# A change to a kernel

A Trainium2 kernel in raw Bass. Each change is traced through the code before it is run; then its result is given, and at the end why.

## The inputs

The reference program's inputs, by name, type and shape:

~~~text
x: float32 [4, 256, 128]
ctx_1024: float32 [4, 256, 128]
mask_BxS2_bf0: bool [4, 256]
L0_xattn_Wq: float32 [128, 128]
L0_xattn_bq: float32 [128]
L0_xattn_Wk: float32 [128, 128]
L0_xattn_bk: float32 [128]
L0_xattn_Wv: float32 [128, 128]
L0_xattn_bv: float32 [128]
L0_xattn_Wo: float32 [128, 128]
L0_xattn_bo: float32 [128]
L0_ffn_k0: bool [256, 512]
L0_ffn_k1: bool [512, 512]
L0_ffn_k2: bool [512, 128]
L0_ffn_s0: float32 []
L0_ffn_s1: float32 []
L0_ffn_s2: float32 []
~~~

## The kernel

This version passes the check below. Parts that the changes do not touch are left out, as marked.

~~~python
from contextlib import ExitStack
import concourse.bass as bass
from concourse import mybir
import numpy as np
ALU = mybir.AluOpType
ACT = mybir.ActivationFunctionType
AX = mybir.AxisListType
F32 = mybir.dt.float32
BF16 = mybir.dt.bfloat16
F16 = mybir.dt.float16
U8 = mybir.dt.uint8
P = 128
B, T, C = 4, 256, 128
H, HD = 16, 8
NB = T // P
FH = 512
KC = FH // P
EPS = 1e-5
PARTS = 3
SLOTS = 8
EXTRA = SLOTS - 1
MASKF = PARTS
SROWS = SLOTS * HD
PAIRS = H // 2
G = 4
NG = B * H // G
GPB = H // G
VW = 32
LNS = 2.0 ** 11
S0S = 2.0 ** -4
S1S = 2.0 ** -9
OUTS = 16.0
RINGED = ("T", "Q", "K", "V", "M", "N1", "N1b", "N2", "N3", "N4", "Fa", "Fb", "Ga", "Gb", "O")
POST = [dict(N1=0, N1b=1, N2=3, N3=5, N3x=5, N4=9, Fa=12, Fb=13, Ga=18, Ga2=19, Gb=22, Gb2=23, O=27)] * (B - 1) + \
       [dict(N1=0, N1b=0, N2=2, N3=4, N3x=4, N4=6, Fa=8, Fb=8, Ga=10, Ga2=10, Gb=11, Gb2=11, O=13)]
LATER = {
    "act": dict(N4=1, Fa=1, Fb=1, Ga2=1, Gb2=1, X1=0, X3=0),
    "dve": dict(Q=1, K=1, V=1, N1=1, N1b=1, N3=1, N3x=3, N4=2, Fa=2, Fb=2, Ga2=1, Gb2=1, O=1),
    "pool": dict(N3=2),
}
MLAG = 3
SPLIT1 = 0
PREP2, PREP3 = 2, 9
LOADS = ((0, 2), (0,), (0, 4), (0, 4))
WARM = 10
LAG = 12
PVLAG = 1
S1N, S2N, MN, PN = 2, 2, 3, 8
def program(nc, d):
    heads = B * H
    side = {}
    def at(step, *task):
        side.setdefault(step, []).append(task)
    for b in range(B):
        first = (-1, -1, PREP2, PREP3)[b]
        for kind, dt in dict(T=0, Q=2, K=3, V=4, X0=5, X1=6, X2=7, X3=8, X4=9, Y=11).items():
            at(first if b == 0 or (b == 1 and dt < 5) else dt - 5 + SPLIT1 if b == 1 else first + dt, kind, b)
        for c in range(len(LOADS[b])):
            end = 2 * (LOADS[b] + (PAIRS,))[c + 1]
            at(-1 if b == 0 else SPLIT1 + 7 if b == 1 else H * (b - 2) + end + LAG + 1, "Z", (b, c))
    for b in range(B):
        s = H * (b + 1) + LAG + PVLAG + 1
        for kind, dt in POST[b].items():
            at(s + dt, kind, b)
    at(4, "keep", 0)
    for n, what in enumerate(("w1", "w1", "w1", "w1", "w2", "xb", "xb", "xb", "xb")):
        at(5 + 2 * n, what, min(n, n - 5) if what == "xb" else n)
    for g in range(NG):
        at(G * g + G + MLAG, "M", g)
    steps = sorted(x for x in side if x >= 0)
    def tasks_at(engine, step):
        if step == -1:
            return side[-1]
        return [(kind, b) for s in range(step + 1) for kind, b in side.get(s, [])
                if s + LATER.get(engine, {}).get(kind, 0) == step]
    last_step = max(max(steps) + 3, heads + LAG + PVLAG + 1)
    order = [t for s in range(-1, last_step + 1) for t in side.get(s, []) if t[0] in RINGED]
    slot_of, before, last, used = {}, {}, {}, {}
# ... lines 79 to 81 left out
        before[t] = order[last[k]] if k in last else "maxima" if k >= MN else None
        slot_of[t] = (k, used.get(k, 0))
        last[k], used[k] = n, used.get(k, 0) + 1
    with ExitStack() as ctx:
        def sb(name, shape, dt):
            return ctx.enter_context(nc.sbuf_tensor(name, shape, dt))
        def sem(name):
            return ctx.enter_context(nc.semaphore(name))
        s1 = [ctx.enter_context(nc.psum_tensor(f"s1_{i}", [P, 512], F32)) for i in range(S1N)]
        s2 = [ctx.enter_context(nc.psum_tensor(f"s2_{i}", [P, 512], F32)) for i in range(S2N)]
        pv = ctx.enter_context(nc.psum_tensor("pv", [P, 512], F32))
        misc = [ctx.enter_context(nc.psum_tensor(f"misc{i}", [P, 512], F32)) for i in range(MN)] + s1
        x_sb = sb("x_sb", [P, B, NB, C], F32)
        c_sb = sb("c_sb", [P, B, NB, C], F32)
        wqk = sb("wqk", [P, 4 * C], F32)
        wq, wk = wqk[:, 0:2 * C], wqk[:, 2 * C:4 * C]
        wvo = sb("wvo", [P, 2 * C], F32)
        wv, wo = wvo[:, 0:C], wvo[:, C:2 * C]
        small = sb("small", [P, 3 * C + 4 + 3], F32)
        ident, bvb, bob = (small[:, i * C:(i + 1) * C] for i in range(3))
        qkbias, sc = small[:, 3 * C:3 * C + 4], small[:, 3 * C + 4:3 * C + 7]
        identb = sb("identb", [P, P], BF16)
        rot = sb("rot", [P, 4, T], F32)
        mask8 = sb("mask8", [B, T], U8)
        maskb = sb("maskb", [B, T], BF16)
        maskT = sb("maskT", [P, B, NB], U8)
        k0 = sb("k0", [P, 2, FH], U8)
        k1 = sb("k1", [P, KC, FH], U8)
        k2 = sb("k2", [P, KC, C], U8)
        sgn = sb("sgn", [P, 8], F32)
        w0d = sb("w0d", [P, 2, FH], F32)
        w0 = sb("w0", [P, FH], F16)
# ... lines 114 to 120 left out
        rs1 = sb("rs1", [P, B * NB], F32)
        xn = sb("xn", [P, B, NB, C], F32)
        xb = sb("xb", [P, B, NB, C], F32)
        xcT = sb("xcT", [P, B, 2, T], F32)
        rca = sb("rca", [P, B, 2, T], F32)
        rcb = sb("rcb", [P, B, 2, T], F32)
        rq, rr = rca, rcb
        parts = sb("parts", [P, B, 2, PARTS, T], BF16)
        warm = sb("warm", [P, 512], BF16)
        qz = sb("qz", [P, 2, H, T], BF16)
        ks = sb("ks", [P, B, PAIRS, T], BF16)
        va = sb("va", [P, B, NB, H, VW], F32)
        pt = sb("pt", [P, PN, NB, T], F32)
        mx = sb("mx", [P, NG, NB, G], F32)
        mr = sb("mr", [P, NG, 2, NB, G], F32)
        mh = sb("mh", [P, NG, NB, G, PARTS], BF16)
        mT = sb("mT", [2 * PARTS, NG, 2, T], BF16)
        attU = sb("attU", [P, 2, GPB, T], F32)
        rden = sb("rden", [P, B, NB, H], F32)
# ... lines 140 to 144 left out
        ve2 = sb("ve2", [P, B * NB], F32)
        rs2 = sb("rs2", [P, B * NB], F32)
        ln2 = sb("ln2", [P, B, NB, C], F32)
        lnh = sb("lnh", [P, 2, T], F16)
        lnl = sb("lnl", [P, 2, T], F16)
        r1h = sb("r1h", [P, 2, KC, T], F16)
        r1l = sb("r1l", [P, 2, KC, T], F16)
        r2h = sb("r2h", [P, 2, KC, T], F16)
        r2l = sb("r2l", [P, 2, KC, T], F16)
        o_sb = sb("o_sb", [P, B, NB, C], F32)
        x_first, x_rest, c_first, c_rest = (sem(n) for n in ("x_first", "x_rest", "c_first", "c_rest"))
        x_in = [x_first] + [x_rest] * (B - 1)
        c_in = [c_first] + [c_rest] * (B - 1)
        small_in, identb_in, wqk_in, wvo_in, rot_in = (
            sem(n) for n in ("small_in", "identb_in", "wqk_in", "wvo_in", "rot_in"))
        mask_in, maskT_in, k0_in, k1_in, k2_in = (sem(n) for n in ("mask_in", "maskT_in", "k0_in", "k1_in", "k2_in"))
        extra_out, mask_out, ones_in = sem("extra_out"), sem("mask_out"), sem("ones_in")
        parts_out = [sem(f"parts_out{b}") for b in range(B)]
        stack_in = [[sem(f"stack_in{b}_{c}") for c in range(len(LOADS[b]))] for b in range(B)]
        shift_in = [sem(f"shift_in{g}") for g in range(NG)]
        out_done = sem("out_done")
        misc_full = [sem(f"misc_full{i}") for i in range(MN + S1N)]
        names = ("half_set", "va_set", "keep_done", "warm_set", "qz_even_set", "qz_odd_set", "maskb_done", "stats1", "aggr1", "var1", "rstd1", "xn_done", "xb_done",
                 "xcT_done", "rc_done", "va_done",
                 "sgn_step", "w0_step", "w0_done", "w1_done", "w2_done", "alpha_step",
                 "s1_full", "max_done", "m_step", "mparts_done", "mT_done", "s2_full", "exp_done",
                 "pv_full", "attU_done", "rden_done", "att_done", "attT_done", "x1_done", "stats2", "aggr2",
                 "var2", "pow2", "rstd2", "ln2_done", "lnh_done", "lnl_done", "r1h_done", "r1l_done", "r2h_done",
                 "r2l_done", "o_done")
        S = {n: sem(n) for n in names}
        split_q0, split_k0 = sem("split_q0"), sem("split_k0")
        split_done = [(split_q0, split_k0)] + [(x, x) for x in (sem(f"split{b}") for b in range(1, B))]
        sm = lambda n: S[n]
        block = ctx.enter_context(nc.Block())
        @block.sync
        def _(sp):
            sp.dma_start(x_sb[:, 0], d["x"][0].rearrange("(n p) c -> p n c", p=P)).then_inc(x_first, 16)
            sp.dma_start(wqk[:], d["wqk"]).then_inc(wqk_in, 16)
            tail = "b (n p) c -> p (b n) c"
            sp.dma_start(x_sb[:, 1:].rearrange("p b n c -> p (b n) c"), d["x"][1:].rearrange(tail, p=P)).then_inc(x_rest, 16)
            sp.dma_start(rot[:], d["rot"]).then_inc(rot_in, 16)
            sp.dma_start(mask8[:], d["mask"]).then_inc(mask_in, 16)
            sp.dma_start(d["scr"][:, :, :, EXTRA].rearrange("b i p t -> b (i p) t"),
                         d["extra"].unsqueeze(0).to_broadcast([B, 2 * P, T])).then_inc(extra_out, 16)
            sp.dma_start(wvo[:], d["wvo"]).then_inc(wvo_in, 16)
            sp.dma_start(c_sb[:, 1:].rearrange("p b n c -> p (b n) c"), d["ctx"][1:].rearrange(tail, p=P)).then_inc(c_rest, 16)
            sp.dma_start(identb[:], d["identb"]).then_inc(identb_in, 16)
            sp.dma_start(k0[:], d["k0"].rearrange("(i p) f -> p i f", p=P)).then_inc(k0_in, 16)
            sp.dma_start(maskT[:], d["maskT"]).then_inc(maskT_in, 16)
            sp.wait_ge(sm("maskb_done"), 1)
            sp.wait_ge(extra_out, 16)
            sp.dma_start(d["scr"][:, 1, :, EXTRA].rearrange("b (j e) t -> e b j t", e=2 * HD)[MASKF],
                         maskb[:].unsqueeze(1).to_broadcast([B, PAIRS, T])).then_inc(mask_out, 16)
            sp.wait_ge(sm("qz_odd_set"), 1)
            r = SLOTS * MASKF + EXTRA
            sp.dma_start(qz[r:r + 1].rearrange("p w (j e) t -> p (w j) e t", e=2)[:, :, 1],
                         d["extra"][MASKF:MASKF + 1].unsqueeze(1).to_broadcast([1, 2 * PAIRS, T])).then_inc(ones_in, 16)
            def split_part(i, b, part):
                sp.wait_ge(split_done[b][i], (2, 4, 5)[part])
            def store_parts(b):
                q, k = d["scr"][b, 0], d["scr"][b, 1]
                split_part(1, b, 0)
                sp.dma_start(k[:, 0:3], parts[:, b, 1, 0:1].to_broadcast([P, 3, T])).then_inc(parts_out[b], 16)
                split_part(0, b, 0)
                sp.dma_start(q[:, 6:7], parts[:, b, 0, 0:1]).then_inc(parts_out[b], 16)
                split_part(1, b, 1)
                sp.dma_start(k[:, 3:6], parts[:, b, 1, 1:2].to_broadcast([P, 3, T])).then_inc(parts_out[b], 16)
                split_part(1, b, 2)
                sp.dma_start(k[:, 6:7], parts[:, b, 1, 2:3]).then_inc(parts_out[b], 16)
                split_part(0, b, 2)
                sp.dma_start(q[:, 0:6].rearrange("p (m s) t -> p m (s t)", m=2),
                             parts[:, b, 0].rearrange("p s t -> p (s t)").unsqueeze(1).to_broadcast([P, 2, 3 * T]))\
                    .then_inc(parts_out[b], 16)
            def load_stacks(b, c):
                q, k = d["scr"][b, 0], d["scr"][b, 1]
                js = slice(LOADS[b][c], (LOADS[b] + (PAIRS,))[c + 1])
                if b == 0 and c == 0:
                    sp.wait_ge(mask_out, 16)
                    sp.wait_ge(sm("qz_even_set"), 1)
                    sp.wait_ge(sm("qz_odd_set"), 1)
                sp.wait_ge(parts_out[b], 5 * 16)
                sp.dma_start(ks[:, b, js], k.rearrange("(j e) s t -> (e s) j t", e=2 * HD)[:, js]).then_inc(stack_in[b][c], 16)
                if b >= 2:
                    sp.wait_ge(sm("s2_full"), H * (b - 2) + 2 * js.stop)
# ... lines 229 to 234 left out
            def shift(g):
                b, h0 = divmod(G * g, H)
                sp.wait_ge(sm("mT_done"), g + 1)
                for par in range(2):
                    r = SROWS * par + EXTRA
                    sp.dma_start(qz[r:r + SLOTS * (PARTS - 1) + 1:SLOTS, b % 2, h0 + par:h0 + G:2],
                                 mT[PARTS * par:PARTS * (par + 1), g]).then_inc(shift_in[g], 16)
            def store(b):
                sp.wait_ge(sm("o_done"), b + 1)
                sp.dma_start(d["out"][b].rearrange("(n p) c -> p n c", p=P), o_sb[:, b]).then_inc(out_done, 16)
            for s in range(-1, last_step + 1):
                for t in side.get(s, []):
# ... lines 247 to 259 left out
        def split(eng, b, i, step):
            done = split_done[b][i % 2]
            of = slice(0, 2) if i == 2 else slice(i, i + 1)
            r, rest = rq[:, b, of], rr[:, b, of]
            part = [parts[:, b, of, k] for k in range(PARTS)]
            copy = eng.copy if eng is nc.scalar else eng.tensor_copy if eng is nc.vector else None
            if step == 0:
                eng.wait_ge(sm("rc_done"), 4 * b + (4 if i == 2 else 2 * i + 2))
                ins = eng.tensor_tensor(r, rca[:, b, of], rcb[:, b, of], ALU.add)
            else:
                eng.wait_ge(done, step)
                if step == 1:
                    ins = copy(part[0], r)
                if step == 2:
                    ins = eng.tensor_tensor(rest, r, part[0], ALU.subtract)
                if step == 3:
                    ins = copy(part[1], rest)
                if step == 4:
                    ins = eng.tensor_tensor(part[2], rest, part[1], ALU.subtract)
            ins.then_inc(done, 1)
        @block.tensor
        def _(pe):
            def bank(task):
                k, _ = slot_of[task]
                return misc[k], misc_full[k]
# ... lines 285 to 300 left out
            def T_(b):
                pe.wait_ge(sm("xn_done"), b + 1)
                pe.wait_ge(c_in[b], 16)
                if b == 0:
                    pe.wait_ge(small_in, 16)
                ps, full = claim(("T", b))
                for n in range(NB):
                    pe.transpose(ps[:, n * P:(n + 1) * P], xn[:, b, n], ident[:])
                for n in range(NB):
                    mm = pe.transpose(ps[:, T + n * P:T + (n + 1) * P], c_sb[:, b, n], ident[:])
                mm.then_inc(full, 1)
            def QK_(b, kind):
                pe.wait_ge(sm("xcT_done"), b + 1)
                if b == 0 and kind == "Q":
                    pe.wait_ge(wqk_in, 16)
                ps, full = claim((kind, b))
                w, i = (wq, 0) if kind == "Q" else (wk, 1)
                for r in range(2):
                    mm = pe.matmul(ps[:, r * T:(r + 1) * T], w[:, r * C:(r + 1) * C], xcT[:, b, i], start=True, stop=True)
                mm.then_inc(full, 1)
            def V_(b):
                if b == 0:
                    pe.wait_ge(wvo_in, 16)
                ps, full = claim(("V", b))
                for n in range(NB):
                    mm = pe.matmul(ps[:, n * C:(n + 1) * C], xcT[:, b, 1, n * P:(n + 1) * P], wv[:], start=True, stop=True)
                mm.then_inc(full, 1)
            def M_(g):
                pe.wait_ge(sm("mparts_done"), g + 1)
                ps, full = claim(("M", g))
                out = ps[:].bitcast(BF16)
                if g == 0:
                    pe.wait_ge(identb_in, 16)
                for m in range(2):
                    for n in range(NB):
                        at_ = (m * NB + n) * P
                        mm = pe.transpose(out[0:2 * PARTS, at_:at_ + P],
                                          mh[:, g, n, 2 * m:2 * m + 2].rearrange("p g k -> p (g k)"), identb[:])
                mm.then_inc(full, 1)
            def score_max(i):
                b, h = divmod(i, H)
                if i == 0:
                    pe.wait_ge(ones_in, 16)
                if h % 2 == 0 and h // 2 in LOADS[b]:
                    pe.wait_ge(stack_in[b][LOADS[b].index(h // 2)], 3 * 16)
                if i >= S1N:
                    pe.wait_ge(sm("max_done"), i - S1N + 1)
                for n in range(NB):
                    mm = pe.matmul(s1[i % S1N][:, n * T:(n + 1) * T], qz[:, b % 2, h, n * P:(n + 1) * P],
                                   ks[:, b, h // 2], start=True, stop=True)
                mm.then_inc(sm("s1_full"), 1)
            def score_exp(i):
                b, h = divmod(i, H)
                if i % G == 0:
                    pe.wait_ge(shift_in[i // G], 2 * 16)
                if i >= S2N:
                    pe.wait_ge(sm("exp_done"), i - S2N + 1)
                for n in range(NB):
                    mm = pe.matmul(s2[i % S2N][:, n * T:(n + 1) * T], ks[:, b, h // 2, n * P:(n + 1) * P],
                                   qz[:, b % 2, h], start=True, stop=True)
                mm.then_inc(sm("s2_full"), 1)
            def values(g, n):
                b, h0 = divmod(G * g, H)
                if n == 0:
                    pe.wait_ge(sm("exp_done"), G * (g + 1))
                    pe.wait_ge(sm("va_done"), NB * (b + 1))
                    if g == 0:
                        pe.wait_ge(sm("va_set"), 1)
# ... lines 369 to 374 left out
                if n == NB - 1:
                    mm.then_inc(sm("pv_full"), 1)
            def N1_(b, n):
                pe.wait_ge(sm("attU_done"), GPB * (b + 1))
                ps, full = claim(("N1" if n == 0 else "N1b", b))
                for q in range(GPB):
                    mm = pe.transpose(ps[:, q * P:(q + 1) * P], attU[:, b % 2, q, n * P:(n + 1) * P], ident[:])
                mm.then_inc(full, 1)
            def N2_(b):
                ps, full = claim(("N2", b))
                for n in range(NB):
                    pe.wait_ge(sm("att_done"), NB * b + n + 1)
                    mm = pe.transpose(ps[:, n * P:(n + 1) * P], att[:, b, n], ident[:])
                mm.then_inc(full, 1)
            def N3_(b):
                pe.wait_ge(sm("attT_done"), b + 1)
                ps, full = claim(("N3", b))
                for n in range(NB):
                    mm = pe.matmul(ps[:, n * C:(n + 1) * C], attT[:, b, n * P:(n + 1) * P], wo[:], start=True, stop=True)
                mm.then_inc(full, 1)
            def N4_(b):
                ps, full = claim(("N4", b))
                for n in range(NB):
                    pe.wait_ge(sm("ln2_done"), NB * b + n + 1)
                    mm = pe.transpose(ps[:, n * P:(n + 1) * P], ln2[:, b, n], ident[:])
                mm.then_inc(full, 1)
            def F_(b, f):
                if b == 0 and f == 0:
                    pe.wait_ge(sm("w0_done"), 1)
                ps, full = claim(("Fa" if f == 0 else "Fb", b))
                for o in range(2):
                    w = w0[:, (2 * f + o) * P:(2 * f + o + 1) * P]
                    for part, done in ((lnh, "lnh_done"), (lnl, "lnl_done")):
                        pe.wait_ge(sm(done), b + 1)
                        mm = pe.matmul(ps[:, o * T:(o + 1) * T], w, part[:, b % 2], start=part is lnh, stop=part is lnl)
                mm.then_inc(full, 1)
            def G_(b, f, o):
                kind = ("Ga", "Gb")[f]
# ... lines 413 to 421 left out
                if o == 1:
                    mm.then_inc(full, 1)
            def O_(b):
                if b == 0:
                    pe.wait_ge(sm("w2_done"), 1)
                ps, full = claim(("O", b))
                for n in range(NB):
                    for part, done in ((r2h, "r2h_done"), (r2l, "r2l_done")):
                        for k in range(KC):
                            pe.wait_ge(sm(done), 2 * b + k // 2 + 1)
                            mm = pe.matmul(ps[:, n * C:(n + 1) * C], part[:, b % 2, k, n * P:(n + 1) * P], w2[:, k],
                                           start=(part is r2h and k == 0), stop=(part is r2l and k == KC - 1))
                mm.then_inc(full, 1)
            tasks = {"T": T_, "Q": lambda b: QK_(b, "Q"), "K": lambda b: QK_(b, "K"), "V": V_, "M": M_,
                     "N1": lambda b: N1_(b, 0), "N1b": lambda b: N1_(b, 1), "N2": N2_, "N3": N3_, "N4": N4_,
                     "Fa": lambda b: F_(b, 0), "Fb": lambda b: F_(b, 1), "Ga": lambda b: G_(b, 0, 0),
                     "Ga2": lambda b: G_(b, 0, 1), "Gb": lambda b: G_(b, 1, 0), "Gb2": lambda b: G_(b, 1, 1), "O": O_}
            pe.wait_ge(sm("warm_set"), 1)
            for _ in range(WARM):
                pe.matmul(s1[0][:], warm[:, 0:P], warm[:], start=True, stop=True)
            for kind, b in tasks_at("pe", -1):
                if kind in tasks:
                    tasks[kind](b)
            for s in range(last_step + 1):
                if s < heads:
                    score_max(s)
                if 0 <= s - LAG < heads:
                    score_exp(s - LAG)
                e = s - LAG - PVLAG
                if 0 <= e < heads and e % G == G - 1:
                    values(e // G, 0)
                if 0 <= e - 1 < heads and (e - 1) % G == G - 1:
                    values((e - 1) // G, 1)
                for kind, b in tasks_at("pe", s):
                    if kind in tasks:
                        tasks[kind](b)
        @block.vector
        def _(v):
            def open_(task):
                k, use = slot_of[task]
                v.wait_ge(misc_full[k], use + 1)
                return misc[k]
            def norm1(b):
                v.wait_ge(x_in[b], 16)
                for n in range(NB):
                    v.bn_stats(st1[:, b * NB + n], x_sb[:, b, n]).then_inc(sm("stats1"), 1)
                v.wait_ge(sm("stats1"), NB * (b + 1))
                for n in range(NB):
                    v.bn_aggr(mv1[:, b * NB + n], st1[:, b * NB + n]).then_inc(sm("aggr1"), 1)
            def norm1b(b):
                v.wait_ge(sm("rstd1"), b + 1)
                for n in range(NB):
                    i = b * NB + n
                    ins = v.tensor_scalar(xn[:, b, n], x_sb[:, b, n], mv1[:, i, 0:1], rs1[:, i:i + 1], ALU.subtract, ALU.mult)
                ins.then_inc(sm("xn_done"), 1)
            def rope(b, kind):
                i = 0 if kind == "Q" else 1
                if b == 0 and i == 0:
                    v.wait_ge(rot_in, 16)
                    v.wait_ge(small_in, 16)
                ps = open_((kind, b))
                v.scalar_tensor_tensor(rca[:, b, i], ps[:, 0:T], qkbias[:, 2 * i:2 * i + 1], rot[:, 2 * i], ALU.add, ALU.mult)\
                    .then_inc(sm("rc_done"), 1)
                v.scalar_tensor_tensor(rcb[:, b, i], ps[:, T:2 * T], qkbias[:, 2 * i + 1:2 * i + 2], rot[:, 2 * i + 1],
                                       ALU.add, ALU.mult).then_inc(sm("rc_done"), 1)
            def V_(b):
                ps = open_(("V", b))
                for n in range(NB):
                    ins = v.tensor_tensor(va[:, b, n, :, 0:HD], ps[:, n * C:(n + 1) * C].rearrange("p (h e) -> p h e", h=H),
                                          bvb[:].rearrange("p (h e) -> p h e", h=H), ALU.add)
                    ins.then_inc(sm("va_done"), 1)
            def maximum(i):
                g, j = divmod(i, G)
                v.wait_ge(sm("s1_full"), i + 1)
                v.tensor_reduce(mx[:, g, :, j], s1[i % S1N][:].rearrange("p (n t) -> p n t", n=NB), AX.X, ALU.max)\
                    .then_inc(sm("max_done"), 1)
            def N1_(b, n):
                ps = open_(("N1" if n == 0 else "N1b", b))
                heads_ = ps[:].rearrange("p (h w) -> p h w", w=VW)
                v.reciprocal(rden[:, b, n], heads_[:, :, HD]).then_inc(sm("rden_done"), 1)
                v.wait_ge(sm("rden_done"), NB * b + n + 1)
                v.tensor_tensor(att[:, b, n].rearrange("p (h e) -> p h e", h=H), heads_[:, :, 0:HD],
                                rden[:, b, n].unsqueeze(2).to_broadcast([P, H, HD]), ALU.mult).then_inc(sm("att_done"), 1)
            def N3_(b):
                ps = open_(("N3", b))
                v.wait_ge(sm("xb_done"), b + 1)
                v.tensor_tensor(x1[:, b].rearrange("p n c -> p (n c)"), ps[:, 0:NB * C], xb[:, b].rearrange("p n c -> p (n c)"),
                                ALU.add).then_inc(sm("x1_done"), 1)
                v.wait_ge(sm("x1_done"), b + 1)
                for n in range(NB):
                    v.bn_stats(st2[:, b * NB + n], x1[:, b, n]).then_inc(sm("stats2"), 1)
                v.wait_ge(sm("stats2"), NB * (b + 1))
                for n in range(NB):
                    v.bn_aggr(mv2[:, b * NB + n], st2[:, b * NB + n]).then_inc(sm("aggr2"), 1)
            def N3b_(b):
                v.wait_ge(sm("rstd2"), b + 1)
                for n in range(NB):
                    i = b * NB + n
                    v.tensor_scalar(ln2[:, b, n], x1[:, b, n], mv2[:, i, 0:1], rs2[:, i:i + 1], ALU.subtract, ALU.mult)\
                        .then_inc(sm("ln2_done"), 1)
            def N4_(b):
                ps = open_(("N4", b))
                v.wait_ge(sm("lnh_done"), b + 1)
                v.scalar_tensor_tensor(lnl[:, b % 2], ps[:, 0:T], LNS, lnh[:, b % 2], ALU.mult, ALU.subtract).then_inc(sm("lnl_done"), 1)
            def relu_lo(b, f, kinds, hi, lo, hi_done, lo_done):
                ps = open_((kinds[f], b))
                v.wait_ge(sm(hi_done), 2 * b + f + 1)
                v.scalar_tensor_tensor(lo[:, b % 2, 2 * f:2 * f + 2].rearrange("p k t -> p (k t)"), ps[:], 0.0,
                                       hi[:, b % 2, 2 * f:2 * f + 2].rearrange("p k t -> p (k t)"), ALU.max, ALU.subtract)\
                    .then_inc(sm(lo_done), 1)
            def O_(b):
                ps = open_(("O", b))
                if b == 0:
                    v.wait_ge(sm("alpha_step"), 3)
                v.scalar_tensor_tensor(o_sb[:, b].rearrange("p n c -> p (n c)"), ps[:, 0:NB * C], alpha[:, 2:3],
                                       x1[:, b].rearrange("p n c -> p (n c)"), ALU.mult, ALU.add).then_inc(sm("o_done"), 1)
            tasks = {"Q": lambda b: rope(b, "Q"), "K": lambda b: rope(b, "K"), "V": V_,
                     "N1": lambda b: N1_(b, 0), "N1b": lambda b: N1_(b, 1), "N3": N3_, "N3x": N3b_, "N4": N4_,
                     "Fa": lambda b: relu_lo(b, 0, ("Fa", "Fb"), r1h, r1l, "r1h_done", "r1l_done"),
                     "Fb": lambda b: relu_lo(b, 1, ("Fa", "Fb"), r1h, r1l, "r1h_done", "r1l_done"),
                     "Ga2": lambda b: relu_lo(b, 0, ("Ga", "Gb"), r2h, r2l, "r2h_done", "r2l_done"),
                     "Gb2": lambda b: relu_lo(b, 1, ("Ga", "Gb"), r2h, r2l, "r2h_done", "r2l_done"), "O": O_}
            v.memset(qz[SROWS:P, :, 0::2, :].bitcast(mybir.dt.uint32), 0).then_inc(sm("qz_even_set"), 1)
            norm1(0)
            norm1b(0)
            v.wait_ge(mask_in, 16)
            v.tensor_scalar(maskb[:], mask8[:], -3.0e38, None, ALU.mult).then_inc(sm("maskb_done"), 1)
            norm1(1)
            rope(0, "Q")
            rope(0, "K")
            for step in range(5):
                split(nc.vector, 0, 1, step)
            norm1b(1)
            V_(0)
            norm1(2)
            norm1(3)
            norm1b(2)
            norm1b(3)
            rope(1, "Q")
            rope(1, "K")
            V_(1)
            for s in range(last_step + 1):
                if s < heads:
                    maximum(s)
                for kind, b in tasks_at("dve", s):
                    if kind in tasks:
                        tasks[kind](b)
        @block.scalar
        def _(a):
            a.dma_start(small[:], d["small"]).then_inc(small_in, 16)
            a.dma_start(c_sb[:, 0], d["ctx"][0].rearrange("(n p) c -> p n c", p=P)).then_inc(c_first, 16)
            def open_(task):
                k, use = slot_of[task]
                a.wait_ge(misc_full[k], use + 1)
                return misc[k]
            def T_(b):
                ps = open_(("T", b))
                a.copy(xcT[:, b].rearrange("p i t -> p (i t)"), ps[:]).then_inc(sm("xcT_done"), 1)
            def M_(g):
                ps = open_(("M", g))
                a.copy(mT[:, g].rearrange("p m t -> p (m t)"), ps[:].bitcast(BF16)[0:2 * PARTS, 0:2 * T]).then_inc(sm("mT_done"), 1)
            def exponential(i):
                a.wait_ge(sm("s2_full"), i + 1)
                if i >= PN:
                    a.wait_ge(sm("pv_full"), (i - PN) // G + 1)
                a.activation(pt[:, i % PN].rearrange("p n t -> p (n t)"), s2[i % S2N][:], ACT.Exp).then_inc(sm("exp_done"), 1)
            def attU_copy(g):
                b = g // GPB
                if b >= 2 and g % GPB == 0:
                    a.wait_ge(sm("att_done"), NB * (b - 1))
                a.wait_ge(sm("pv_full"), g + 1)
                a.copy(attU[:, b % 2, g % GPB], pv[:, 0:T]).then_inc(sm("attU_done"), 1)
            def N2_(b):
                ps = open_(("N2", b))
                a.copy(attT[:, b], ps[:, 0:T]).then_inc(sm("attT_done"), 1)
            def N4_(b):
                ps = open_(("N4", b))
                if b >= 2:
                    a.wait_ge(sm("r1h_done"), 2 * (b - 1))
                a.activation(lnh[:, b % 2], ps[:, 0:T], ACT.Copy, scale=LNS).then_inc(sm("lnh_done"), 1)
            def relu_hi(b, f, kinds, hi, hi_done):
                ps = open_((kinds[f], b))
                a.activation(hi[:, b % 2, 2 * f:2 * f + 2].rearrange("p k t -> p (k t)"), ps[:], ACT.Relu)\
                    .then_inc(sm(hi_done), 1)
            tasks = {"X1": lambda b: split(nc.scalar, b, 2, 1), "X3": lambda b: split(nc.scalar, b, 2, 3), "T": T_, "M": M_, "N2": N2_, "N4": N4_,
                     "Fa": lambda b: relu_hi(b, 0, ("Fa", "Fb"), r1h, "r1h_done"),
                     "Fb": lambda b: relu_hi(b, 1, ("Fa", "Fb"), r1h, "r1h_done"),
                     "Ga2": lambda b: relu_hi(b, 0, ("Ga", "Gb"), r2h, "r2h_done"),
                     "Gb2": lambda b: relu_hi(b, 1, ("Ga", "Gb"), r2h, "r2h_done")}
            T_(0)
            split(nc.scalar, 0, 0, 1)
            split(nc.scalar, 0, 0, 3)
            T_(1)
            for s in range(last_step + 1):
                if 0 <= s - LAG < heads:
                    exponential(s - LAG)
                e = s - LAG - PVLAG - 1
                if 0 <= e < heads and e % G == G - 1:
                    attU_copy(e // G)
                for kind, b in tasks_at("act", s):
                    if kind in tasks:
                        tasks[kind](b)
        @block.gpsimd
        def _(p):
            p.memset(warm[:], 0.0).then_inc(sm("warm_set"), 1)
            p.memset(half[:], -0.5).then_inc(sm("half_set"), 1)
            p.memset(qz[0:SROWS, :, 1::2, :].bitcast(mybir.dt.uint32), 0).then_inc(sm("qz_odd_set"), 1)
            def rstd(b, mv, ve, out, aggr, var):
                cols = slice(NB * b, NB * (b + 1))
                p.wait_ge(sm(aggr), NB * (b + 1))
                p.tensor_scalar(ve[:, cols], mv[:, cols, 1], EPS, None, ALU.add).then_inc(sm(var), 1)
                p.wait_ge(sm(var), b + 1)
                return p.tensor_tensor(out, ve[:, cols], half[:, cols], ALU.pow)
            p.wait_ge(sm("half_set"), 1)
            def norm1(b):
                rstd(b, mv1, ve1, rs1[:, NB * b:NB * (b + 1)], "aggr1", "var1").then_inc(sm("rstd1"), 1)
            norm1(0)
            p.memset(va[:, :, :, :, HD + 1:VW], 0.0).then_inc(sm("va_set"), 1)
            split(nc.gpsimd, 0, 0, 0)
            norm1(1)
            split(nc.gpsimd, 0, 0, 2)
            split(nc.gpsimd, 0, 0, 4)
            norm1(2)
            norm1(3)
            p.wait_ge(small_in, 16)
            n = 0
            def step(ins):
                nonlocal n
                n += 1
                ins.then_inc(sm("w0_step"), 1)
                p.wait_ge(sm("w0_step"), n)
            step(p.tensor_scalar(sgn[:, 0:2], sc[:, 0:2], 0.0, 2.0, ALU.is_ge, ALU.mult))
            step(p.tensor_scalar(sgn[:, 2:4], sgn[:, 0:2], -1.0, None, ALU.add))
# ... lines 655 to 665 left out
            def xb_(b):
                p.wait_ge(x_in[b], 16)
                for n_ in range(NB):
                    ins = p.tensor_tensor(xb[:, b, n_], x_sb[:, b, n_], bob[:], ALU.add)
                ins.then_inc(sm("xb_done"), 1)
            def shift_parts(g):
                p.wait_ge(sm("max_done"), G * (g + 1))
                out = [mh[:, g, :, :, k] for k in range(PARTS)]
                p.tensor_scalar(out[0], mx[:, g], -1.0, None, ALU.mult).then_inc(sm("m_step"), 1)
                p.wait_ge(sm("m_step"), 4 * g + 1)
                p.tensor_tensor(mr[:, g, 0], mx[:, g], out[0], ALU.add).then_inc(sm("m_step"), 1)
                p.wait_ge(sm("m_step"), 4 * g + 2)
                p.tensor_scalar(out[1], mr[:, g, 0], -1.0, None, ALU.mult).then_inc(sm("m_step"), 1)
                p.wait_ge(sm("m_step"), 4 * g + 3)
                p.tensor_tensor(mr[:, g, 1], mr[:, g, 0], out[1], ALU.add).then_inc(sm("m_step"), 1)
                p.wait_ge(sm("m_step"), 4 * g + 4)
                p.tensor_scalar(out[2], mr[:, g, 1], -1.0, None, ALU.mult).then_inc(sm("mparts_done"), 1)
            def keep_column():
                p.wait_ge(maskT_in, 16)
                p.tensor_scalar(va[:, :, :, :, HD].rearrange("p b n h -> p (b n) h"),
                                maskT[:].rearrange("p b n -> p (b n)").unsqueeze(2).to_broadcast([P, B * NB, H]),
                                -1.0, 1.0, ALU.mult, ALU.add).then_inc(sm("keep_done"), 1)
            def N3_(b):
                cols = slice(b * NB, (b + 1) * NB)
                p.wait_ge(sm("aggr2"), NB * (b + 1))
                rstd(b, mv2, ve2, rs2[:, cols], "aggr2", "var2").then_inc(sm("rstd2"), 1)
            def w12(k):
                if k == 0:
                    p.wait_ge(k1_in, 16)
                if k < KC:
                    ins = p.tensor_scalar(w1[:, k], k1[:, k], sgn[:, 6:7], sgn[:, 7:8], ALU.mult, ALU.add)
                    if k == KC - 1:
                        ins.then_inc(sm("w1_done"), 1)
                else:
                    p.wait_ge(k2_in, 16)
                    p.tensor_scalar(w2[:], k2[:], 2.0, -1.0, ALU.mult, ALU.add).then_inc(sm("w2_done"), 1)
            for s in range(last_step + 1):
                if s % G == G - 1 and s < heads:
                    shift_parts(s // G)
                for kind, b in tasks_at("pool", s):
                    if kind in ("X0", "X2", "X4"):
                        split(nc.gpsimd, b, 2, int(kind[1]))
                    if kind == "keep":
                        keep_column()
                    if kind in ("w1", "w2"):
                        w12(b)
                    if kind == "xb":
                        xb_(b)
                    if kind == "N3":
                        N3_(b)
def rotation_tables():
    f = np.float32
    scale_vec = (np.arange(0, HD, 2, dtype=f) + f(0.4 * HD)) / f(1.4 * HD)
    power = np.arange(-T // 2, -T // 2 + T, dtype=f) / f(64)
    scale = (scale_vec[None, :] ** power[:, None]).astype(f)
    inv_freq = (1.0 / f(10000.0) ** (np.arange(HD // 2, dtype=f) / f(HD // 2))).astype(f)
    ang = np.arange(T, dtype=f)[:, None] * inv_freq[None, :]
    sin, cos = np.sin(ang), np.cos(ang)
    sign = np.where(np.arange(HD) % 2 == 0, f(-1), f(1))
    rows = []
    for sc, by in ((scale, f(HD ** -0.5)), (f(1) / scale, f(1))):
        rows.append(np.repeat(cos * sc, 2, axis=1).T * by)
        rows.append(np.repeat(sin * sc, 2, axis=1).T * sign[:, None] * by)
    table = np.stack([np.tile(r, (H, 1)) for r in rows], axis=1)
    return np.ascontiguousarray(table.astype(f))
def kernel(**inputs):
    import concourse.bacc as bacc
    import ml_dtypes
    from concourse.bass_utils import run_bass_kernel_spmd
    g = {k: np.asarray(v) for k, v in inputs.items()}
    swap = np.arange(C).reshape(-1, 2)[:, ::-1].reshape(-1)
    wq, wk, bq, bk = (g[f"L0_xattn_{n}"] for n in ("Wq", "Wk", "bq", "bk"))
    extra = np.zeros((2, H, HD, T), np.float32)
    extra[0, :, MASKF] = 1
    extra[1, :, :PARTS] = 1
    extra = extra.reshape(2 * P, T)
    arrays = {
        "x": g["x"], "ctx": g["ctx_1024"], "mask": g["mask_BxS2_bf0"],
        "maskT": g["mask_BxS2_bf0"].reshape(B, NB, P).transpose(2, 0, 1),
        "wqk": np.concatenate([wq, wq[:, swap], wk, wk[:, swap]], axis=1),
        "wvo": np.concatenate([g["L0_xattn_Wv"], g["L0_xattn_Wo"]], axis=1),
        "small": np.concatenate([
            np.eye(P, dtype=np.float32), np.broadcast_to(g["L0_xattn_bv"], (P, C)),
            np.broadcast_to(g["L0_xattn_bo"], (P, C)), np.stack([bq, bq[swap], bk, bk[swap]], axis=1),
            np.broadcast_to(np.stack([g["L0_ffn_s0"], g["L0_ffn_s1"], g["L0_ffn_s2"]]), (P, 3))], axis=1),
        "k0": g["L0_ffn_k0"], "k1": g["L0_ffn_k1"], "k2": g["L0_ffn_k2"],
        "identb": np.eye(P).astype(ml_dtypes.bfloat16), "extra": extra.astype(ml_dtypes.bfloat16),
        "rot": rotation_tables(),
    }
    arrays = {k: np.ascontiguousarray(v) for k, v in arrays.items()}
    nc = bacc.Bacc("TRN2", target_bir_lowering=False, num_devices=1)
    d = {k: nc.dram_tensor(f"in_{k}", v.shape, mybir.dt.from_np(v.dtype), kind="ExternalInput").ap()
         for k, v in arrays.items()}
    d["scr"] = nc.dram_tensor("scr", (B, 2, P, SLOTS, T), BF16, kind="Internal").ap()
    d["mask_scr"] = nc.dram_tensor("mask_scr", (1, B * T), BF16, kind="Internal").ap()
    d["out"] = nc.dram_tensor("out", (B, T, C), F32, kind="ExternalOutput").ap()
    program(nc, d)
    r = run_bass_kernel_spmd(nc, [{f"in_{k}": v for k, v in arrays.items()}], core_ids=[0])
    return r.results[0]["out"]
~~~

## The check

Each version is built for the chip and then run in the instruction-level simulator with its race detector on. The run must end, and the outputs must be finite and agree with the reference within bounds. A version can fail by a data race, a semaphore race, a deadlock, NaN or inf, wrong values, a read of memory that it has not written, or a refusal by the build. The simulator fills memory that was never written with NaN and refuses most reads of bytes that still belong to an earlier tile. The race detector takes semaphore waits and drains, with what follows from them, as order. Queue order serves between TensorE's matmuls and transposes, except in the row-tile case below; on another engine it does not order a compute instruction's write after an earlier compute instruction's read, whatever the distance. It also counts as data races, when nothing orders them, two engines on one PSUM bank and 32-partition quadrant, reads included; two matmuls from different row tiles of one tiling mode into one bank and quadrant; and two Pool instructions in which different Q7 cores both read or both write the same 16 partitions, the cores being counted from each operand's start partition. A wait on an engine's compute instruction covers its earlier compute instructions. Most reads of SBUF or PSUM bytes last written under another tensor's name are refused, padding included.

## Change 1, to the kernel above

~~~diff
--- before.py
+++ after.py
@@ -22,6 +22,7 @@
 MASKF = PARTS
 SROWS = SLOTS * HD
 PAIRS = H // 2
+QPART, KPART = (0, 1, 2, 0, 1, 2, 0), (0, 0, 0, 1, 1, 1, 2)
 G = 4
 NG = B * H // G
 GPB = H // G
@@ -36,15 +37,18 @@
 LATER = {
     "act": dict(N4=1, Fa=1, Fb=1, Ga2=1, Gb2=1, X1=0, X3=0),
     "dve": dict(Q=1, K=1, V=1, N1=1, N1b=1, N3=1, N3x=3, N4=2, Fa=2, Fb=2, Ga2=1, Gb2=1, O=1),
-    "pool": dict(N3=2),
+    "pool": dict(N3=2, L=1),
 }
 MLAG = 3
-SPLIT1 = 0
-PREP2, PREP3 = 2, 9
-LOADS = ((0, 2), (0,), (0, 4), (0, 4))
+SPLIT1 = 3
+PREP2, PREP3 = 5, 11
+FIRST = 2
+LOADS = ((2, 4), (0,), (0, 4), (0, 4))
 WARM = 10
+WARM2 = 10
 LAG = 12
 PVLAG = 1
+NSEL = FIRST * PARTS * 3 + 2
 S1N, S2N, MN, PN = 2, 2, 3, 8
 def program(nc, d):
     heads = B * H
@@ -52,9 +56,15 @@
     def at(step, *task):
         side.setdefault(step, []).append(task)
     for b in range(B):
-        first = (-1, -1, PREP2, PREP3)[b]
-        for kind, dt in dict(T=0, Q=2, K=3, V=4, X0=5, X1=6, X2=7, X3=8, X4=9, Y=11).items():
-            at(first if b == 0 or (b == 1 and dt < 5) else dt - 5 + SPLIT1 if b == 1 else first + dt, kind, b)
+        first = (-1, 0, PREP2, PREP3)[b]
+        stages = dict(L=-5, Lx=-2, T=0, Q=2, K=3, V=4, X0=5, X1=6, X2=7, X3=8, X4=9, Y=11)
+        if b == 0:
+            stages = {kind: 0 for kind in stages}
+        if b == 1:
+            stages = dict(L=-1, Lx=-1, T=-1, Q=0, K=1, V=2, **{k: SPLIT1 + n for n, k in enumerate(("X0", "X1", "X2", "X3", "X4"))},
+                          Y=SPLIT1 + 6)
+        for kind, dt in stages.items():
+            at(-1 if b == 0 else dt if b == 1 else max(0, first + dt), kind, b)
         for c in range(len(LOADS[b])):
             end = 2 * (LOADS[b] + (PAIRS,))[c + 1]
             at(-1 if b == 0 else SPLIT1 + 7 if b == 1 else H * (b - 2) + end + LAG + 1, "Z", (b, c))
@@ -101,6 +111,7 @@
         ident, bvb, bob = (small[:, i * C:(i + 1) * C] for i in range(3))
         qkbias, sc = small[:, 3 * C:3 * C + 4], small[:, 3 * C + 4:3 * C + 7]
         identb = sb("identb", [P, P], BF16)
+        sel = sb("sel", [FIRST * 2 * HD, NSEL, P], BF16)
         rot = sb("rot", [P, 4, T], F32)
         mask8 = sb("mask8", [B, T], U8)
         maskb = sb("maskb", [B, T], BF16)
@@ -127,6 +138,7 @@
         rq, rr = rca, rcb
         parts = sb("parts", [P, B, 2, PARTS, T], BF16)
         warm = sb("warm", [P, 512], BF16)
+        ones = sb("ones", [1, 512], BF16)
         qz = sb("qz", [P, 2, H, T], BF16)
         ks = sb("ks", [P, B, PAIRS, T], BF16)
         va = sb("va", [P, B, NB, H, VW], F32)
@@ -151,10 +163,11 @@
         r1l = sb("r1l", [P, 2, KC, T], F16)
         r2h = sb("r2h", [P, 2, KC, T], F16)
         r2l = sb("r2l", [P, 2, KC, T], F16)
-        o_sb = sb("o_sb", [P, B, NB, C], F32)
+        o_sb = xn
         x_first, x_rest, c_first, c_rest = (sem(n) for n in ("x_first", "x_rest", "c_first", "c_rest"))
         x_in = [x_first] + [x_rest] * (B - 1)
         c_in = [c_first] + [c_rest] * (B - 1)
+        sel_in = sem("sel_in")
         small_in, identb_in, wqk_in, wvo_in, rot_in = (
             sem(n) for n in ("small_in", "identb_in", "wqk_in", "wvo_in", "rot_in"))
         mask_in, maskT_in, k0_in, k1_in, k2_in = (sem(n) for n in ("mask_in", "maskT_in", "k0_in", "k1_in", "k2_in"))
@@ -165,7 +178,7 @@
         out_done = sem("out_done")
         misc_full = [sem(f"misc_full{i}") for i in range(MN + S1N)]
         names = ("half_set", "va_set", "keep_done", "warm_set", "qz_even_set", "qz_odd_set", "maskb_done", "stats1", "aggr1", "var1", "rstd1", "xn_done", "xb_done",
-                 "xcT_done", "rc_done", "va_done",
+                 "ones_set", "stack_full", "first_k", "first_q", "xcT_done", "rc_done", "va_done",
                  "sgn_step", "w0_step", "w0_done", "w1_done", "w2_done", "alpha_step",
                  "s1_full", "max_done", "m_step", "mparts_done", "mT_done", "s2_full", "exp_done",
                  "pv_full", "attU_done", "rden_done", "att_done", "attT_done", "x1_done", "stats2", "aggr2",
@@ -184,6 +197,7 @@
             sp.dma_start(x_sb[:, 1:].rearrange("p b n c -> p (b n) c"), d["x"][1:].rearrange(tail, p=P)).then_inc(x_rest, 16)
             sp.dma_start(rot[:], d["rot"]).then_inc(rot_in, 16)
             sp.dma_start(mask8[:], d["mask"]).then_inc(mask_in, 16)
+            sp.dma_start(sel[:], d["sel"]).then_inc(sel_in, 16)
             sp.dma_start(d["scr"][:, :, :, EXTRA].rearrange("b i p t -> b (i p) t"),
                          d["extra"].unsqueeze(0).to_broadcast([B, 2 * P, T])).then_inc(extra_out, 16)
             sp.dma_start(wvo[:], d["wvo"]).then_inc(wvo_in, 16)
@@ -337,9 +351,33 @@
                         mm = pe.transpose(out[0:2 * PARTS, at_:at_ + P],
                                           mh[:, g, n, 2 * m:2 * m + 2].rearrange("p g k -> p (g k)"), identb[:])
                 mm.then_inc(full, 1)
+            def first_stack(j):
+                rows = slice(0, FIRST * 2 * HD)
+                def select(ps, i, at_):
+                    for k in range(PARTS):
+                        if j == 0:
+                            pe.wait_ge((split_q0, split_k0)[i], (2, 4, 5)[k])
+                        pe.matmul(ps, sel[:, at_ + k], parts[rows, 0, i, k], start=(k == 0), stop=False)
+                if j == 0:
+                    pe.wait_ge(sel_in, 16)
+                kps = (s1[0], s2[0])[j][:, 0:T]
+                select(kps, 1, PARTS * j)
+                if j == 0:
+                    pe.wait_ge(sm("maskb_done"), 1)
+                    pe.wait_ge(sm("ones_set"), 1)
+                pe.matmul(kps, sel[0:B, NSEL - 2], maskb[:], start=False, stop=False)
+                pe.matmul(kps, sel[0:1, NSEL - 1], ones[:, 0:T], start=False, stop=True).then_inc(sm("stack_full"), 1)
+                for par in range(2):
+                    qps = (s2[1], pv)[j][:, par * T:(par + 1) * T]
+                    select(qps, 0, PARTS * (FIRST + 2 * j + par))
+                    mm = pe.matmul(qps, sel[0:1, NSEL - 2], ones[:, 0:T], start=False, stop=True)
+                mm.then_inc(sm("stack_full"), 1)
             def score_max(i):
                 b, h = divmod(i, H)
-                if i == 0:
+                if i < 2 * FIRST and i % 2 == 0:
+                    pe.wait_ge(sm("first_k"), i // 2 + 1)
+                    pe.wait_ge(sm("first_q"), i // 2 + 1)
+                if i == 2 * FIRST:
                     pe.wait_ge(ones_in, 16)
                 if h % 2 == 0 and h // 2 in LOADS[b]:
                     pe.wait_ge(stack_in[b][LOADS[b].index(h // 2)], 3 * 16)
@@ -440,6 +478,11 @@
             for _ in range(WARM):
                 pe.matmul(s1[0][:], warm[:, 0:P], warm[:], start=True, stop=True)
             for kind, b in tasks_at("pe", -1):
+                if kind == "T" and b == 1:
+                    for _ in range(WARM2):
+                        pe.matmul(s1[0][:], warm[:, 0:P], warm[:], start=True, stop=True)
+                    for j in range(FIRST):
+                        first_stack(j)
                 if kind in tasks:
                     tasks[kind](b)
             for s in range(last_step + 1):
@@ -535,7 +578,10 @@
                     v.wait_ge(sm("alpha_step"), 3)
                 v.scalar_tensor_tensor(o_sb[:, b].rearrange("p n c -> p (n c)"), ps[:, 0:NB * C], alpha[:, 2:3],
                                        x1[:, b].rearrange("p n c -> p (n c)"), ALU.mult, ALU.add).then_inc(sm("o_done"), 1)
-            tasks = {"Q": lambda b: rope(b, "Q"), "K": lambda b: rope(b, "K"), "V": V_,
+            def first_k(j):
+                v.wait_ge(sm("stack_full"), 2 * j + 1)
+                v.tensor_copy(ks[:, 0, j], (s1[0], s2[0])[j][:, 0:T]).then_inc(sm("first_k"), 1)
+            tasks = {"L": norm1, "Lx": norm1b, "Q": lambda b: rope(b, "Q"), "K": lambda b: rope(b, "K"), "V": V_,
                      "N1": lambda b: N1_(b, 0), "N1b": lambda b: N1_(b, 1), "N3": N3_, "N3x": N3b_, "N4": N4_,
                      "Fa": lambda b: relu_lo(b, 0, ("Fa", "Fb"), r1h, r1l, "r1h_done", "r1l_done"),
                      "Fb": lambda b: relu_lo(b, 1, ("Fa", "Fb"), r1h, r1l, "r1h_done", "r1l_done"),
@@ -552,14 +598,9 @@
             for step in range(5):
                 split(nc.vector, 0, 1, step)
             norm1b(1)
+            first_k(0)
             V_(0)
-            norm1(2)
-            norm1(3)
-            norm1b(2)
-            norm1b(3)
-            rope(1, "Q")
-            rope(1, "K")
-            V_(1)
+            first_k(1)
             for s in range(last_step + 1):
                 if s < heads:
                     maximum(s)
@@ -608,9 +649,17 @@
                      "Fb": lambda b: relu_hi(b, 1, ("Fa", "Fb"), r1h, "r1h_done"),
                      "Ga2": lambda b: relu_hi(b, 0, ("Ga", "Gb"), r2h, "r2h_done"),
                      "Gb2": lambda b: relu_hi(b, 1, ("Ga", "Gb"), r2h, "r2h_done")}
+            def first_q(j):
+                a.wait_ge(sm("stack_full"), 2 * j + 2)
+                if j == 0:
+                    a.wait_ge(ones_in, 16)
+                    a.wait_ge(sm("qz_even_set"), 1)
+                a.copy(qz[:, 0, 2 * j:2 * j + 2].rearrange("p h t -> p (h t)"), (s2[1], pv)[j][:]).then_inc(sm("first_q"), 1)
             T_(0)
             split(nc.scalar, 0, 0, 1)
             split(nc.scalar, 0, 0, 3)
+            for j in range(FIRST):
+                first_q(j)
             T_(1)
             for s in range(last_step + 1):
                 if 0 <= s - LAG < heads:
@@ -624,6 +673,7 @@
         @block.gpsimd
         def _(p):
             p.memset(warm[:], 0.0).then_inc(sm("warm_set"), 1)
+            p.memset(ones[:], 1.0).then_inc(sm("ones_set"), 1)
             p.memset(half[:], -0.5).then_inc(sm("half_set"), 1)
             p.memset(qz[0:SROWS, :, 1::2, :].bitcast(mybir.dt.uint32), 0).then_inc(sm("qz_odd_set"), 1)
             def rstd(b, mv, ve, out, aggr, var):
@@ -637,12 +687,10 @@
                 rstd(b, mv1, ve1, rs1[:, NB * b:NB * (b + 1)], "aggr1", "var1").then_inc(sm("rstd1"), 1)
             norm1(0)
             p.memset(va[:, :, :, :, HD + 1:VW], 0.0).then_inc(sm("va_set"), 1)
+            norm1(1)
             split(nc.gpsimd, 0, 0, 0)
-            norm1(1)
             split(nc.gpsimd, 0, 0, 2)
             split(nc.gpsimd, 0, 0, 4)
-            norm1(2)
-            norm1(3)
             p.wait_ge(small_in, 16)
             n = 0
             def step(ins):
@@ -705,6 +753,8 @@
                 for kind, b in tasks_at("pool", s):
                     if kind in ("X0", "X2", "X4"):
                         split(nc.gpsimd, b, 2, int(kind[1]))
+                    if kind == "L":
+                        norm1(b)
                     if kind == "keep":
                         keep_column()
                     if kind in ("w1", "w2"):
@@ -728,6 +778,17 @@
         rows.append(np.repeat(sin * sc, 2, axis=1).T * sign[:, None] * by)
     table = np.stack([np.tile(r, (H, 1)) for r in rows], axis=1)
     return np.ascontiguousarray(table.astype(f))
+def selections():
+    s = np.zeros((FIRST * 2, HD, NSEL, 2, HD, SLOTS), np.float32)
+    for j in range(FIRST):
+        for par in range(2):
+            for e in range(HD):
+                for slot in range(EXTRA):
+                    s[2 * j + par, e, PARTS * j + KPART[slot], par, e, slot] = 1
+                    s[2 * j + par, e, PARTS * (FIRST + 2 * j + par) + QPART[slot], par, e, slot] = 1
+    s[0, 0, NSEL - 2, 0, MASKF, EXTRA] = 1
+    s[0, 0, NSEL - 1, :, :PARTS, EXTRA] = 1
+    return s.reshape(FIRST * 2 * HD, NSEL, P)
 def kernel(**inputs):
     import concourse.bacc as bacc
     import ml_dtypes
@@ -750,7 +811,7 @@
             np.broadcast_to(np.stack([g["L0_ffn_s0"], g["L0_ffn_s1"], g["L0_ffn_s2"]]), (P, 3))], axis=1),
         "k0": g["L0_ffn_k0"], "k1": g["L0_ffn_k1"], "k2": g["L0_ffn_k2"],
         "identb": np.eye(P).astype(ml_dtypes.bfloat16), "extra": extra.astype(ml_dtypes.bfloat16),
-        "rot": rotation_tables(),
+        "rot": rotation_tables(), "sel": selections().astype(ml_dtypes.bfloat16),
     }
     arrays = {k: np.ascontiguousarray(v) for k, v in arrays.items()}
     nc = bacc.Bacc("TRN2", target_bir_lowering=False, num_devices=1)
~~~

### Trace

1. Hunks in order.
- QPART, KPART: part per slot.
- LATER pool L=1; SPLIT1=3; PREP2/3=5/11; FIRST=2; LOADS[0]=(2,4); WARM2; NSEL=2*3*3+2=20.
- Stage table gains L and Lx, moving batch 1's Q, K, V to steps 0, 1, 2.
- New SBUF `sel` [32,20,128] and `ones` [1,512]; `o_sb = xn`.
- New semaphores sel_in, ones_set, stack_full, first_k, first_q; SP loads `sel`.
- PE: `first_stack` writes s1[0], s2[1], s2[0], pv; `score_max` gets new waits; WARM2 runs before T(1).
- DVE: `first_k`; norms of 2 and 3 and rope/V of 1 leave the prelude.
- ACT: `first_q` before T_(1). Pool: `ones` memset, norm1(1) moved up, L tasks.
- Host: `selections()`.

2. Selection matrices. K columns are 3j+KPART, 0..5. Q columns are 3*(2+2j+par)+QPART, with bases 6, 9, 12, 15, ending at 17. The specials are 18 and 19, so NSEL=20 fits. Output partition is 64*par+8*e+slot, the same order as `"(j e) s t -> (e s) j t"` with e=16. QPART (0,1,2,0,1,2,0) equals the stores of q[:,0:6] and q[:,6:7]; KPART equals the three k stores.

3. Are the extra rows the same? Column 18 selects row 8*3+7=31; column 19 selects rows 7, 15, 23, 71, 79, 87. K gets the mask in row 31 and ones in those six, as `extra[1, :, :PARTS]` gives. `maskb` has 4 rows, but sel rows 1..3 of column 18 are zero, and -3e38*0 is finite. Q gets row 31 = 1 for either parity. The old path also had row 95 = 1 for odd heads, but K's row 95 is 0, so the product is unchanged. Apart from row 31, rows of the other parity and the shift rows come out zero, as the maximum needs. Each PSUM element is one bf16 value times one, exact in the bf16 copy.

4. Accumulation groups. Parities 0 and 1 share bank s2[1] (then pv) in columns 0:256 and 256:512. The second group's start clears the bank's bits; does that damage the first? The PSUM page of the Trainium skill says bits are cleared, not data, and the first group has already ended with stop=True. Contractions of 32, 4 and 1 rows all start at partition 0, so they use one row tile.

5. Reads by PE. j=0 waits sel_in 16, split_k0 2, 4, 5, maskb_done, ones_set, then split_q0 2, 4, 5. These counts match steps 1, 3 and 4 of `split`, each incrementing by one. j=1 reads the same parts, later on PE. Lone rows `ones[:, 0:T]` are written by the Pool memset.

6. stack_full runs 1 (K0), 2 (Q0), 3 (K1), 4 (Q1), all by PE. first_k waits 1 and 3; first_q waits 2 and 4. Banks: DVE reads s1[0] then s2[0]; ACT reads s2[1] then pv; while each is read PE writes another. score_max(0), writing s1[0], waits first_k 1 and first_q 1. score_max(2) waits both at 2, so score_exp(0), score_exp(1) and values(0) come after all four reads. Warm matmuls precede the start of K0 on PE.

7. qz writes. `first_q` overwrites qz[:,0,0:4] on all partitions. Earlier writers are the Pool memset of odd heads, the DVE memset of even heads and the ones DMA. The DMA is issued after qz_odd_set; ACT waits ones_in 16 and qz_even_set 1, which closes all three. LOADS[0]=(2,4) gives js 2:4 and 4:8, disjoint from ks pairs 0, 1 (the qz destinations are in left-out lines). score_max(4) finds pair 2 at index 0 and waits 48, and also ones_in. The shift DMA to heads 0..3 follows mT_done, hence all four maxima and first_q. Batch 2's first load waits s2_full 8.

8. Prelude progress. PE runs T0, Q0, K0, V0, first_stack 0 and 1, T1. V0's DVE reader follows first_k(0); first_k(0) needs PE past V0, whose claim (partly left out) should concern an earlier ring user. DVE needs rstd1 2 from Pool, whose norm1(1) now precedes its split; it needs aggr1 4, issued on DVE before the ropes. ACT's T_(1) follows first_q(1), which needs stack_full 4 before PE reaches T1. No cycle.

9. Removed calls reappear? Batch 1: Q, K, V on DVE at steps 1, 2, 3, then X0 at Pool step 3 waiting rc_done 8. X4 is at 7, Y at 9, Z at 10, first score at 16. Side[-1] is skipped by tasks_at for steps >= 0, so batch 1's norm is not repeated. Batch 2: L DVE 0, Pool 1, Lx 3, T 5, Q 7, X0 10, Y 16, Z 21. Batch 3: L 6, Pool 7, Lx 9, T 11, X4 20, Y 22.

10. Middle trip: Pool step 7 runs shift_parts(1) for max_done 8, produced on DVE at step 7, then norm1(3); DVE's Lx at 9 waits after that. Steps 7 to 9 of the ring are Q2, M0, K2, V2; V2's slot, three back, is Q2's, read on DVE at step 8 after maximum(8), whose scores PE has issued. No task waits on later PE work.

11. Alias: O_(b) writes xn[:,b] after opening the O bank. That PE increment comes after T_(b), the only reader of xn[:,b], so the overwrite is ordered. The store reads the same tensor object after o_done.

12. Space. Printed tensors before, less left-out ones: 192420 bytes. Left-out tensors cannot be summed exactly; sizes implied by uses are w1 4096, w2 1024, att, attT, x1 4096 each, and about 600 of statistics: near 18000. Before is near 210420; +5120+1024-4096 gives near 212470. The Trainium skill's SBUF page gives about 208 KiB usable, about 212,800. It fits by some 300 bytes, with small padding; this remains the uncertain spot.

13. Legality: PE writes fp32 PSUM from bf16 SBUF operands; DVE and ACT read PSUM into bf16 SBUF; Pool touches only SBUF. PSUM still has 3+2+2+1=8 banks. About five semaphores are added.

14. Weighing: no fault found. The riskiest new access is first_q's overwrite of qz, closed by `a.wait_ge(ones_in, 16)` with `a.wait_ge(sm("qz_even_set"), 1)`. Residual doubt lies in the SBUF margin and the left-out claim. The forecast is that it passes.

Verdict before the run: it passes the check (chance of passing: 84 in 100).

### Result

The version passed the check.

## Why change 1 passed

A near version failed with a data race:

~~~text
PsumBankConflict: PSUM bank conflict (core 0): DVE READ(s2_0) and the earlier PE WRITE(s2_0) both use PSUM bank 2, partitions 0-31, and nothing orders them: the earlier instruction is PE instruction #48 and engine DVE is only synchronized with PE instructions through #35.
Prior Instruction I-273 :  PE Matmult out=[dt.float32@s2_0_set+256:[[512, 128], [1, 256]]] in=[dt.bfloat16@ones_set:[[512, 1], [1, 256]], dt.bfloat16@sel_set+2432:[[2560, 1], [1, 128]]] start_tensor_calc=False stop_tensor_calc=True tile_size=(32, 128) tile_position=(0, 0)  update:S[stack_full]++1
[cut]
~~~

From that version to this one:

~~~diff
--- before.py
+++ after.py
@@ -361,5 +361,5 @@
                 if j == 0:
                     pe.wait_ge(sel_in, 16)
-                kps = s2[0][:, j * T:(j + 1) * T]
+                kps = (s1[0], s2[0])[j][:, 0:T]
                 select(kps, 1, PARTS * j)
                 if j == 0:
@@ -581,5 +581,5 @@
             def first_k(j):
                 v.wait_ge(sm("stack_full"), 2 * j + 1)
-                v.tensor_copy(ks[:, 0, j], s2[0][:, j * T:(j + 1) * T]).then_inc(sm("first_k"), 1)
+                v.tensor_copy(ks[:, 0, j], (s1[0], s2[0])[j][:, 0:T]).then_inc(sm("first_k"), 1)
             tasks = {"L": norm1, "Lx": norm1b, "Q": lambda b: rope(b, "Q"), "K": lambda b: rope(b, "K"), "V": V_,
                      "N1": lambda b: N1_(b, 0), "N1b": lambda b: N1_(b, 1), "N3": N3_, "N3x": N3b_, "N4": N4_,
~~~

The place most easily broken is the hand-over of the K stacks from PE to DVE. After `stack_full` reaches 1, `first_k(0)` may read while PE continues, with no wait on `first_k`, through the Q matmuls into the K matmuls of j=1.

`kps = (s1[0], s2[0])[j][:, 0:T]` keeps this right. DVE reads `s1[0]` while PE writes `s2[1]`, `s2[0]` and `pv`. PE next writes `s1[0]` in `score_max(0)`, after `first_k` 1.

The near version put both halves in `s2[0]`. Its message names a write to `s2_0` at +256 with sel +2432, which is 19*128, column `NSEL - 1`: the last K matmul of j=1. DVE was ordered only through PE #35. Two Q groups of four matmuls and five K matmuls make 13, and 35+13 is 48, so #35 is K's last matmul for j=0 and the reader is `first_k(0)`.

The columns are disjoint, yet the rule is per bank and 32-partition quadrant. It comes from the message and from the Trainium skill's PSUM page. That page says the chip raises `PSUM_COLLISION` only when the accesses coincide. Whether they would on a chip is not run.

The trace in hindsight. The forecast was right. Step 6 decided it: it listed each bank's reader, noted that "while each is read PE writes another", and tied later reuse to the `first_k` and `first_q` waits. Step 12's printed sum recounts to 192420, and the net growth of 5120+1024-4096 is 2048. Its 18000 for left-out tensors was an estimate; the pass settles the build's space doubt. Steps 8 and 10 leaned on the partly left-out claim and ring lines, and the run ended without deadlock or race.

To carry over. When a producer signals part of a PSUM result and goes on without waiting for its reader, check that its following writes avoid the bank and quadrant being read; disjoint columns are not enough.
